# A change to a kernel

A Trainium2 kernel in raw Bass. Each change is traced through the code before it is run; then its result is given, and at the end why.

## The inputs

From the reference program:

~~~python
kernel_name = 'mk_xattn_ffn_d4_seqx_r8_f45ad8'
~~~

The reference program's inputs, by name, type and shape:

~~~text
x: float32 [4, 256, 128]
ctx_1024: float32 [4, 256, 128]
_lenS2: int32 [4]
mask_BxS2_bf1: bool [4, 256]
mask_1x1xSxS2_if1: int32 [1, 1, 256, 256]
L0_xattn_W_q: float32 [128, 128]
L0_xattn_W_k: float32 [128, 128]
L0_xattn_W_v: float32 [128, 128]
L0_xattn_W_o: float32 [128, 128]
L0_ffn_shared_w1: float32 [512, 128]
L0_ffn_shared_b1: float32 [512]
L0_ffn_shared_w2: float32 [128, 512]
L0_ffn_shared_b2: float32 [128]
L0_ffn_router_w: float32 [8, 128]
L0_ffn_router_b: float32 [8]
L0_ffn_spec_w1: float32 [8, 512, 128]
L0_ffn_spec_b1: float32 [8, 512]
L0_ffn_spec_w2: float32 [8, 128, 512]
L0_ffn_spec_b2: float32 [8, 128]
L1_xattn_wq: float32 [128, 128, 8]
L1_xattn_wk: float32 [128, 128, 8]
L1_xattn_wv: float32 [128, 128, 8]
L1_xattn_bu: float32 [128, 8]
L1_xattn_bv: float32 [128, 8]
L1_xattn_wo: float32 [128, 8, 128]
L1_xattn_pos_w: float32 [128, 128]
L1_ffn_g1: float32 [128]
L1_ffn_be1: float32 [128]
L1_ffn_mix_w: float32 [128, 128]
L1_ffn_mix_b: float32 [128]
L1_ffn_g2: float32 [128]
L1_ffn_be2: float32 [128]
L1_ffn_router_w: float32 [128, 8]
L1_ffn_w1: float32 [8, 128, 512]
L1_ffn_b1: float32 [8, 512]
L1_ffn_w2: float32 [8, 512, 128]
L1_ffn_b2: float32 [8, 128]
L2_xattn_w_q: float32 [128, 128]
L2_xattn_w_k: float32 [128, 128]
L2_xattn_w_v: float32 [128, 128]
L2_xattn_w_o: float32 [128, 128]
L2_ffn_Wr: float32 [128, 8]
L2_ffn_W1: float32 [8, 128, 512]
L2_ffn_W2: float32 [8, 512, 128]
L3_xattn_Wq: float32 [128, 128]
L3_xattn_bq: float32 [128]
L3_xattn_Wk: float32 [128, 128]
L3_xattn_bk: float32 [128]
L3_xattn_Wv: float32 [128, 128]
L3_xattn_bv: float32 [128]
L3_xattn_Wo: float32 [128, 128]
L3_xattn_bo: float32 [128]
L3_ffn_wr: float32 [128, 8]
L3_ffn_br: float32 [8]
L3_ffn_w1: float32 [8, 128, 512]
L3_ffn_b1: float32 [8, 512]
L3_ffn_w2: float32 [8, 512, 128]
L3_ffn_b2: float32 [8, 128]
~~~

## The kernel

This version passes the check below. Parts that the changes do not touch are left out, as marked.

~~~python
import concourse.bass as bass
from concourse import mybir
from contextlib import ExitStack
B, S, D = 4, 256, 128
TOK = B * S
NT = TOK // 128
F, E = 512, 8
FC = F // 128
H1 = 8
BH1 = B * H1
POS = 128
WIN = 2 * S - 1
LN_EPS = 1e-5
BIG_NEG = -float(2 ** 30)
L0_NEG = -float(2 ** 32)
L1_NEG = -3.0e38
NARROW = {"a0": (8, 16, 0.25), "a2": (16, 8, float(8 ** -0.5)), "a3": (16, 8, 1.0)}
LAYER_OF = {"a0": 0, "a2": 1, "a3": 2}
PAIRS = ((0, 0), (0, 1), (1, 0), (1, 1), (0, 2), (2, 0))
MASK_ROW = 96
ROWS = {"a0": 128, "a2": 96, "a3": 96}
FFN = {"f0": (9, 2), "f1": (8, 2), "f2": (8, 2), "f3": (8, 1)}
def build(nc, A, out):
# ... lines 24 to 26 left out
    ctx = ExitStack()
    with ctx:
        def sb(name, shape, dt=fp32):
            return ctx.enter_context(nc.sbuf_tensor(name, shape, dt))
        made = {}
        def sem(name):
            if name not in made:
                made[name] = ctx.enter_context(nc.semaphore(name.replace(".", "_")))
            return made[name]
        narrow = {k: B * h for k, (h, _, _) in NARROW.items()}
        COUNTS = {n: [("a0", c("a0")), ("a2", c("a2")), ("a3", c("a3"))] for n, c in {
            **dict.fromkeys(("k", "kt", "v", "va", "q", "qt", "qp"), lambda k: 2), "kp": lambda k: 1,
            **dict.fromkeys(("S", "nm", "e", "T", "pv"), lambda k: narrow[k]),
            "pte": lambda k: narrow[k] - narrow[k] // 4, "pta": lambda k: narrow[k] // 4,
            **dict.fromkeys(("oe", "ot", "att"), lambda k: narrow[k] // 4),
            **dict.fromkeys(("attT", "ate", "out"), lambda k: B)}.items()}
# ... lines 43 to 48 left out
        norms = halves(("a0", "f0", "a1")) + inner(("f1", "f1b", "f1c")) + halves(("a2", "f2", "a3", "f3"))
        COUNTS |= {"mv": [(k, 1) for k in norms], "rstd": [(k, 1) for k in norms], "xn": [(k, 4) for k in norms]}
        turns = halves(("ctx", "a0", "f0", "a1")) + inner(("f1", "f1n")) + halves(("a2", "f2", "a3", "f3"))
        COUNTS |= {n: [(k, 1) for k in turns] for n in ("tr", "nT")}
        COUNTS["x"] = [("a0", B), ("a1", NT), ("a2", B), ("a3", B)]
        def at(key, name, v):
            base = 0
            for k, total in COUNTS[name]:
                if k == key:
                    assert 0 < v <= total, (key, name, v)
                    return sem(name), base + v
                base += total
# ... lines 61 to 69 left out
        x = sb("x_res", [128, NT, D])
        xn = place("xn", 0, [128, NT, D])
        xm = sb("xm", [128, NT, D])
        nT = [place("nT0", 4096, [128, TOK]), sb("nT1", [128, TOK])]
        cx = sb("cx", [128, NT, D])
        cT = sb("cT", [128, TOK])
        W = sb("W", [128, 9, 2 * F])
        aw = sb("aw", [128, 12, D])
        big = sb("big", [128, 18432])
        late = sb("late", [128, 8192])
        P = [place(f"P{i}", 8192 + 2048 * i, [128, 2, S]) for i in range(2)]
        PTs = [place(f"PTs{i}", 12288 + 2048 * i, [128, 2, S]) for i in range(2)]
# ... lines 82 to 89 left out
        QT = sb("QT", [128, TOK])
        KT = sb("KT", [128, TOK])
        Os = [sb("Os0", [128, S]), sb("Os1", [128, S])]
        att = [sb("att0", [128, 2, D]), sb("att1", [128, 2, D])]
        attT = [sb("attT0", [128, S]), sb("attT1", [128, S])]
        rc = sb("rc", [128, 2, 4])
        madd2 = sb("madd2", [128, 2, S], bf16)
        leni = sb("leni", [128, B], i32)
        lenf = sb("lenf", [128, B])
        qpos = sb("qpos", [128, NT])
        qmask = sb("qmask", [128, NT])
        m1u = sb("m1u", [128, 2 * B], u8)
        m1f = sb("m1f", [128, 2 * B])
        m1bh = sb("m1bh", [128, 2, BH1])
        qkb = sb("qkb", [128, 2])
        rows = sb("rows", [128, 7, D])
# ... lines 106 to 108 left out
        b2 = sb("b2", [9, 3, D])
        mixw = sb("mixw", [128, D])
# ... lines 111 to 116 left out
        bub = sb("bub", [128, 2, H1])
        bst = sb("bst", [128, 2, H1])
        r1 = sb("r1", [128, 4])
        r2 = sb("r2", [128, 4])
        keyrow = big[:, 17920:18176]
        combT = KT[0:9, :]
        m2i = xm[:, 0:4, :].rearrange("p t d -> p (t d)").bitcast(i32).rearrange("p (t k) -> p t k", t=2)
        cmp_a, cmp_b = (QT[:, 512 * i:512 * (i + 1)].rearrange("p (t e f) -> p t e f", t=NT, e=E) for i in range(2))
        Qs, Ks = (big[:, 8192 * i:8192 * (i + 1)].bitcast(bf16).rearrange("p (h t) -> p h t", h=16) for i in range(2))
        parts = big[:, 16384:17920].bitcast(bf16).rearrange("p (c t) -> p c t", c=3)
        T1 = big[:, 0:4096].rearrange("p (q n) -> p q n", n=BH1)
        Q1 = [big[:, 4096 + 2048 * i:6144 + 2048 * i].bitcast(bf16).rearrange("p (q n) -> p q n", n=BH1)
              for i in range(3)]
        ST = big[:, 10240:18432].rearrange("p (c n q) -> p c n q", c=2, n=BH1)
        Va = late[:, 0:4096].rearrange("p (t h w) -> p t h w", t=NT, w=32)
        hid = [late[:, 4096 + 2048 * i:6144 + 2048 * i].rearrange("p (c t) -> p c t", c=FC) for i in range(2)]
        PTs.append(late[:, 4096:4608].rearrange("p (c q) -> p c q", c=2))
        wide = late[:, :].rearrange("p (w h m) -> p w h m", w=8, h=H1)
        WQT, WKT, WVT, WO = (wide[:, i] for i in range(4))
        AQK, CVO = WQT, WVT
        WQ = xm
        QF = late[:, 7168:8192].rearrange("p (s t) -> p s t", s=2)
        PWf = QT
        PW = [KT[:, 256 * i:256 * (i + 1)].bitcast(bf16) for i in range(3)]
        QR = [Os[i][:, :] for i in range(2)]
        GT = [att[i][:, 0, :] for i in range(2)]
        nL, nH = (place(n, 4096 * i, [128, TOK], fp32r) for i, n in enumerate(("nL", "nH")))
        wH, wL = ([place(f"{n}{i}", o + 2048 * i, [128, F], fp32r) for i in range(2)] for n, o in (("wH", 8192), ("wL", 12288)))
        scratch = nc.dram_tensor("parts_scratch", [2, 128, 3, TOK], bf16, kind="Internal").ap()
        bank = [ctx.enter_context(nc.psum_tensor(f"bank{i}", [128, 512], fp32)) for i in range(8)]
        M = [6, 7]
        PVB = [4, 5, M[1]]
        def bank_of(name, usual):
            return 7 if name in ("f1.0", "f1n.0") else M[usual]
# ... lines 151 to 157 stand in the diff
        KV_STEP = {"f1": 8, "f2": 5}
        def bias_step(key, hf):
            return 5 if (key, hf) == ("f1", 0) else 3
        AFTER = dict(zip(ORDER, ORDER[1:]))
        SLOTLOAD = {"f0": 1, "f1": 2, "f2": 3, "f3": 4}
        def x_ready(eng, key, hf=1):
            n = len(ORDER) if key == "out" else ORDER.index(key)
            if n == 0:
                eng.wait_ge(sem("ld.x"), 16)
            elif ORDER[n - 1] in FFN:
                eng.wait_ge(*at(ORDER[n - 1], "acc", (hf + 1) * FFN[ORDER[n - 1]][0]))
            elif ORDER[n - 1] == "a1":
# ... lines 170 to 181 stand in the diff
                    sp.wait_ge(*at(prev, "down", FFN[prev][0] + e + 1))
                sp.dma_start(W[:, e, 0:F], A[f"{key}.w1"][e]).then_inc(sem(f"w.slot{e}"), 16)
                sp.dma_start(W[:, e, F:2 * F].rearrange("p (c d) -> p c d", c=FC),
# ... lines 185 to 191 stand in the diff
                     (rw[:, :, :], A["rw"].rearrange("l d e -> d l e")),
                     (b1[:, 0, :], A["f0.b1"]),
                     (b1[:, 1, 0:8 * FC], A["f1.b1"]),
                     (b1[:, 2, 0:8 * FC], A["f3.b1"]),
                     (b2[:, 0, :], A["f0.b2"]), (b2[0:8, 1, :], A["f1.b2"]), (b2[0:8, 2, :], A["f3.b2"]),
                     (mixw[:, :], A["mixw"]),
# ... lines 198 to 204 stand in the diff
                cols = slice(0, TOK) if half is None else slice(512 * half, 512 * (half + 1))
                dst = (Qs, Ks)[side]
                if side:
                    sp.wait_ge(*at(key, "kp", 1))
# ... lines 209 to 215 stand in the diff
                sp.dma_start(scratch[side, :, :, cols], parts[:, :, cols]).then_inc(sem("st.w"), 16)
                sp.wait_ge(sem("st.w"), done)
                src = scratch[side].rearrange("(h i) c t -> i h c t", i=d)
                for r, pair in enumerate(PAIRS):
# ... lines 220 to 225 stand in the diff
                expert("f0", e)
            sp.wait_ge(*at("a0", "pv", narrow["a0"]))
            sp.wait_ge(sem("c.masks"), 1)
            for i, n in enumerate(("wqT", "wkT", "wvT", "wo")):
                sp.dma_start(wide[:, i], A[f"a1.{n}"]).then_inc(sem("ld.wide"), 16)
            sp.dma_start(WQ[:, :, :], A["a1.wq"]).then_inc(sem("ld.wide"), 16)
            sp.wait_ge(*at("f0", "comb", 2))
            sp.dma_start(PWf[:, 0:WIN], A["a1.pos"]).then_inc(sem("ld.pos"), 16)
            for e in range(8):
                expert("f1", e)
            for key, nxt in (("a2", "f2"), ("a3", "f3")):
                stack(key, 1)
                for e in range(8):
                    if e == 4:
                        stack(key, 0, 0)
                    expert(nxt, e)
                stack(key, 0, 1)
            x_ready(sp, "out")
            sp.dma_start(out.rearrange("(t p) d -> p t d", p=128), x[:, :, :]).then_inc(sem("stored"), 16)
            sp.wait_ge(sem("stored"), 16)
        @block.gpsimd
        def _(pool):
            chain = [0]
            def link(ins):
                chain[0] += 1
                ins.then_inc(sem("pool.chain"), 1)
                pool.wait_ge(sem("pool.chain"), chain[0])
            link(pool.memset(ident[:, :], 0.0))
            link(pool.affine_select(out=ident[:, :], in_=ident[:, :], compare_op=ALU.not_equal, fill=1.0, base=0,
                                    pattern=[[-1, 128]], channel_multiplier=1))
# ... lines 256 to 265 stand in the diff
            pool.affine_select(out=lowert[:, :, :], in_=lowert[:, :, :], compare_op=ALU.is_gt, fill=0.0, base=0,
                               pattern=[[1, E], [-1, E]], channel_multiplier=0).then_inc(sem("c.rest"), 1)
            pool.wait_ge(sem("c.rest"), 1)
            link(pool.memset(comb[:, :, :], 1.0))
            pool.memset(Va[:, :, :, :], 0.0).then_inc(sem("c.Va"), 1)
            def layer_norm_rstd(name):
                ts = slice(4 * int(name[-1]), 4 * int(name[-1]) + 4)
                pool.wait_ge(*at(name, "mv", 1))
                link(pool.tensor_scalar(rstd[:, ts], mv[:, ts, 1], LN_EPS, None, ALU.add))
                pool.tensor_tensor(rstd[:, ts], rstd[:, ts], half[:, ts], ALU.pow).then_inc(sem("rstd"), 1)
                pool.wait_ge(*at(name, "rstd", 1))
            for name in norms:
                layer_norm_rstd(name)
                if name == "f1c.1":
# ... lines 280 to 286 stand in the diff
            v = nc.vector
            def link(ins):
                chain[0] += 1
                ins.then_inc(sem("dve.chain"), 1)
                dve.wait_ge(sem("dve.chain"), chain[0])
            def norm_stats(key, hf, src):
                n = norms.index(f"{key}.{hf}")
                if n:
                    dve.wait_ge(*at(norms[n - 1], "xn", 4))
                for t in range(4 * hf, 4 * hf + 4):
                    ins = v.bn_stats(stats[:, t, :], src[:, t, :])
                link(ins)
                for t in range(4 * hf, 4 * hf + 4):
                    ins = v.bn_aggr(mv[:, t, :], stats[:, t, :])
                ins.then_inc(sem("mv"), 1)
            def norm_apply(key, hf, src, dst):
                dve.wait_ge(*at(f"{key}.{hf}", "rstd", 1))
                for t in range(4 * hf, 4 * hf + 4):
                    v.tensor_scalar(dst[:, t, :], src[:, t, :], mv[:, t, 0:1], rstd[:, t:t + 1],
                                    ALU.subtract, ALU.mult).then_inc(sem("xn"), 1)
            def query_parts(key, hf):
                dve.wait_ge(sem("st.w"), 16 * (3 * LAYER_OF[key] + 1))
                dve.wait_ge(*at(key, "qt", hf + 1))
# ... lines 310 to 334 stand in the diff
                link(v.tensor_tensor(f, f, p0, ALU.subtract))
                link(v.tensor_copy(p1, f))
                v.tensor_tensor(p2, f, p1, ALU.subtract).then_inc(sem(done), 1)
            def keys_parts(key):
                n = LAYER_OF[key]
                dve.wait_ge(*at(key, "kt", 2))
                if n:
                    dve.wait_ge(sem("st.w"), 16 * 3 * n)
# ... lines 343 to 349 stand in the diff
                    dve.wait_ge(*at(key, "v", c + 1))
                    src = bank[M[c]][:, :].rearrange("p (t h w) -> p t h w", t=4, w=d)
                    dst = Vk[:, 4 * c:4 * c + 4, :, 0:d]
                    for t in range(4):
                        if key == "a3":
                            ins = v.tensor_tensor(dst[:, t], src[:, t], rows[:, 5, :].rearrange("p (h w) -> p h w", w=d), ALU.add)
                        else:
                            ins = v.tensor_copy(dst[:, t], src[:, t])
                    ins.then_inc(sem("va"), 1)
            def attention(key):
                H, d, _ = NARROW[key]
# ... lines 361 to 372 stand in the diff
                def evacuate(i):
                    dve.wait_ge(*at(key, "T", i + 1))
                    if i >= 3:
                        dve.wait_ge(*at(key, "pv", i - 2))
                    v.tensor_copy(PTs[i % 3][:, :, :], bank[2 + i % 2][:, :].rearrange("p (c q) -> p c q", c=2))\
                        .then_inc(sem("pte"), 1)
                def normalise(g):
                    b, j = g // G, g % G
                    src = bank[PVB[g % 3]][:, 256:512].rearrange("p (t h w) -> p t h w", t=2, w=32)
                    dve.wait_ge(*at(key, "ot", g + 1))
                    if g:
                        dve.wait_ge(*at(key, "att", g))
                    link(v.reciprocal(rc[:, :, :], src[:, :, :, d]))
                    if key == "a0":
                        link(v.tensor_tensor(rc[:, :, :], rc[:, :, :],
                                             qmask[:, 2 * b:2 * b + 2].unsqueeze(2).broadcast_to([128, 2, 4]), ALU.mult))
                    for t in range(2):
                        if t == 0 and b >= 2 and j == 0:
                            dve.wait_ge(*at(key, "attT", b - 1))
                        ins = v.tensor_tensor(att[b % 2][:, t, 4 * d * j:4 * d * (j + 1)].rearrange("p (h w) -> p h w", w=d),
                                              src[:, t, :, 0:d], rc[:, t, :].unsqueeze(2).broadcast_to([128, 4, d]), ALU.mult)
                    ins.then_inc(sem("att"), 1)
                def residual(b):
                    dve.wait_ge(*at(key, "out", b + 1))
                    xs = x[:, 2 * b:2 * b + 2, :]
                    ins = v.tensor_tensor(xs, xs, bank[M[0]][:, 0:256].rearrange("p (t d) -> p t d", t=2), ALU.add)
                    if key == "a3":
# ... lines 400 to 402 left out
                for i in range(n + 17):
                    if i < n:
                        dve.wait_ge(*at(key, "S", i + 1))
# ... lines 406 to 411 left out
                    if i >= H + 12 and (i - H - 12) % H == 0 and (i - H - 12) // H < B:
# ... lines 413 to 425 left out
            def split_input(key, hf):
# ... lines 427 to 429 left out
                v.tensor_tensor(nL[:, cols], nT[1][:, cols], nH[:, cols].bitcast(fp32), ALU.subtract).then_inc(sem("np"), 1)
            def split_weights(key, u):
# ... lines 432 to 441 left out
                v.tensor_tensor(wL[u % 2][:, :], W[:, e, 0:F], wH[u % 2][:, :].bitcast(fp32), ALU.subtract).then_inc(sem("wp"), 1)
            def router(key, hf):
# ... lines 444 to 451 left out
                if key in ("f0", "f3"):
                    r = int(key == "f3")
                    v.tensor_tensor(lgh, src, rb[:, r:r + 1, :].broadcast_to([128, 4, E]), ALU.add).then_inc(sem("lgc"), 1)
# ... lines 455 to 457 left out
                if keep == 2:
                    link(v.tensor_reduce(tmaxh, lgh, AX.X, ALU.max))
                    v.tensor_tensor(exh, lgh, tmaxh.unsqueeze(2).broadcast_to([128, 4, E]), ALU.subtract).then_inc(sem("d"), 1)
                other = lgh.unsqueeze(2).broadcast_to([128, 4, E, E])
                own = lgh.unsqueeze(3).broadcast_to([128, 4, E, E])
                v.tensor_tensor(ca, other, own, ALU.is_gt)
                link(v.tensor_tensor(cb, other, own, ALU.is_equal))
                link(v.tensor_tensor(cb, cb, lowert[:, :, :].unsqueeze(1).broadcast_to([128, 4, E, E]), ALU.mult))
                link(v.tensor_tensor(ca, ca, cb, ALU.add))
                link(v.tensor_reduce(selh, ca, AX.X, ALU.add))
                if keep == 1:
                    v.tensor_scalar(combh, selh, float(keep), None, ALU.is_lt).then_inc(sem("comb"), 1)
                    return
                link(v.tensor_scalar(selh, selh, float(keep), None, ALU.is_lt))
# ... lines 472 to 474 left out
                link(v.tensor_tensor(selh, selh, exh, ALU.mult))
# ... lines 476 to 478 left out
                v.tensor_tensor(combh, selh, tsumh.unsqueeze(2).broadcast_to([128, 4, E]), ALU.mult).then_inc(sem("comb"), 1)
            def position_windows():
                dve.wait_ge(sem("ld.pos"), 16)
# ... lines 482 to 484 left out
                link(v.tensor_tensor(res, pw, PW[0][:, 0:WIN], ALU.subtract))
                link(v.tensor_copy(PW[1][:, 0:WIN], res))
                v.tensor_tensor(PW[2][:, 0:WIN], res, PW[1][:, 0:WIN], ALU.subtract).then_inc(sem("a1.pw"), 1)
            def ffn(key):
# ... lines 489 to 500 left out
                for u in range(2 * nE):
# ... lines 502 to 516 left out
                    for i in range(4):
                        t = 4 * hf + i
                        ins = v.scalar_tensor_tensor(x[:, t, :], bank[4 + u % 2][:, 128 * i:128 * (i + 1)], comb[:, t, e:e + 1],
                                                     x[:, t, :], ALU.mult, ALU.add)
# ... lines 521 to 529 left out
                    if u == KV_STEP.get(key, 99) + 1:
                        keys_parts(NEXT[key])
                    if u == KV_STEP.get(key, 99) + 2:
                        values(NEXT[key])
# ... lines 534 to 540 left out
            def wide_attention():
# ... lines 542 to 544 left out
                for qh in range(2):
                    for h in range(H1):
                        k = qh * H1 + h
                        dve.wait_ge(sem("a1.qf"), k + 1)
                        parts = [q.rearrange("p q (b h) -> p b q h", h=H1)[:, :, :, h] for q in Q1]
                        qs = QF[:, k % 2, :].rearrange("p (b q) -> p b q", b=B)
                        rs = P[k % 2][:, :, :].rearrange("p c (b q) -> p (c b) q", q=128)
                        link(v.tensor_tensor(rs, qs, parts[0], ALU.subtract))
                        link(v.tensor_copy(parts[1], rs))
                        v.tensor_tensor(parts[2], rs, parts[1], ALU.subtract).then_inc(sem("a1.q"), 1)
                    for u in range(16):
                        n = qh * 16 + u
                        qb, c = divmod(u, 2)
                        dve.wait_ge(sem("a1.S"), n + 1)
                        if u == 0 and qh:
                            dve.wait_ge(sem("a1.T0"), 32)
                        v.tensor_tensor(ST[:, c, :, 16 * qb:16 * qb + 16].rearrange("p n q -> p q n"),
                                        bank[n % 4][:, :].rearrange("p (q n) -> p q n", n=BH1),
                                        m1bh[:, c:c + 1, :].broadcast_to([128, 16, BH1]), ALU.add).then_inc(sem("a1.st"), 1)
                    def head_max(i):
                        dve.wait_ge(sem("a1.T0"), i + 1)
                        v.tensor_reduce(r1[:, i % 4:i % 4 + 1], bank[i % 2][:, 0:256], AX.X, ALU.max, negate=True)\
                            .then_inc(sem("a1.nm"), 1)
                    def head_scale(i):
# ... lines 569 to 571 left out
                        v.tensor_scalar(p, p, r2[:, i % 4:i % 4 + 1], None, ALU.mult).then_inc(sem("a1.p"), 1)
# ... lines 573 to 578 left out
                    for i in range(32 + 5):
# ... lines 580 to 585 left out
                        if i >= 11 + 1 and (i - 12) % 8 == 0 and (i - 12) // 8 < B:
# ... lines 587 to 592 left out
            def inner_layer(hf, stage):
# ... lines 594 to 601 left out
                elif stage == 2:
                    norm_apply("f1b", hf, xn, xm)
                    dve.wait_ge(*at(f"f1b.{hf}", "xn", 4))
                    link(v.tensor_tensor(xm[:, ts, :], xm[:, ts, :], row(0, 4), ALU.mult))
# ... lines 606 to 616 left out
                elif stage == 4:
                    norm_apply("f1c", hf, xm, xn)
                    dve.wait_ge(*at(f"f1c.{hf}", "xn", 4))
                    link(v.tensor_tensor(xn[:, ts, :], xn[:, ts, :], row(3, 4), ALU.mult))
                    v.tensor_tensor(xn[:, ts, :], xn[:, ts, :], row(4, 4), ALU.add).then_inc(sem("f1.n2"), 1)
            for key in ORDER:
                if key in NARROW:
                    attention(key)
                elif key == "a1":
                    wide_attention()
                else:
                    ffn(key)
        @block.scalar
        def _(act):
            a = nc.scalar
            def copy_T(key, hf, dst):
                act.wait_ge(*at(f"{key}.{hf}", "tr", 1))
                a.activation(dst[:, 512 * hf:512 * (hf + 1)], bank[bank_of(f"{key}.{hf}", hf if key == "ctx" else 0)][:, :], ACT.Copy).then_inc(sem("nT"), 1)
            def queries(key, hf):
                scale = NARROW[key][2]
                act.wait_ge(*at(key, "q", hf + 1))
                qt = QT[:, 512 * hf:512 * (hf + 1)]
                if key == "a3":
                    ins = a.activation(qt, bank[M[1 - hf]][:, :], ACT.Identity, bias=qkb[:, 0:1])
                else:
                    ins = a.activation(qt, bank[M[1 - hf]][:, :], ACT.Copy, scale=scale)
                ins.then_inc(sem("qt"), 1)
            def router(key, hf):
                if FFN[key][1] == 2:
                    act.wait_ge(*at(key, "d", hf + 1))
                    exh = ex[:, 4 * hf:4 * hf + 4, :]
# ... lines 648 to 654 stand in the diff
                    kt = KT[:, 512 * c:512 * (c + 1)]
                    if key == "a3":
                        ins = a.activation(kt, bank[M[c]][:, :], ACT.Identity, bias=qkb[:, 1:2])
                    else:
                        ins = a.activation(kt, bank[M[c]][:, :], ACT.Copy)
                    ins.then_inc(sem("kt"), 1)
            def attention(key):
                H, d, scale = NARROW[key]
                n = B * H
                if key == "a0":
                    project(key)
                    copy_T(key, 0, nT[0])
                    queries(key, 0)
                ffn_key = AFTER[key]
                for i in range(n + 17):
                    if i < n:
                        act.wait_ge(*at(key, "nm", i + 1))
                        if i >= 2:
                            act.wait_ge(*at(key, "T", i - 1))
                        for t in range(2):
                            ins = a.activation(P[i % 2][:, t, :], bank[i % 2][:, 256 * t:256 * (t + 1)], ACT.Exp,
                                               bias=negmax[:, i % 4, t:t + 1])
                        ins.then_inc(sem("e"), 1)
                    if 2 <= i <= n + 1 and on_act(i - 2):
                        act.wait_ge(*at(key, "T", i - 1))
                        if i >= 5:
# ... lines 681 to 685 left out
                        act.wait_ge(*at(key, "pv", 4 * g + 4))
                        if g >= 2:
                            act.wait_ge(*at(key, "ot", g - 1))
                        a.activation(Os[g % 2][:, :], bank[PVB[g % 3]][:, 0:256], ACT.Copy).then_inc(sem("oe"), 1)
                    if i >= H + 10 and (i - H - 10) % H == 0 and (i - H - 10) // H < B:
                        b = (i - H - 10) // H
                        act.wait_ge(*at(key, "attT", b + 1))
                        if b >= 2:
                            act.wait_ge(*at(key, "out", b - 1))
                        a.activation(attT[b % 2][:, :], bank[6][:, 0:256], ACT.Copy).then_inc(sem("ate"), 1)
                    if i == 5:
                        copy_T(key, 1, nT[0])
                    if i == 7:
                        queries(key, 1)
                    if i == 2 * H + 17:
                        copy_T(ffn_key, 0, nT[1])
                    if i == 2 * H + 18:
                        router(ffn_key, 0)
            def wide_weights(i):
                act.wait_ge(sem("a1.pre"), i + 1)
                if i < 4:
                    dst = (AQK, CVO)[i // 2][:, 4 * (i % 2):4 * (i % 2) + 4, :]
                    ins = a.activation(dst, bank[M[i % 2]][:, :].rearrange("p (h m) -> p h m", h=4), ACT.Copy)
                else:
                    ins = a.activation(bst[:, 0, :], bank[M[0]][:, 0:H1], ACT.Copy, scale=float(D) ** -0.5)
                ins.then_inc(sem("a1.w"), 1)
# ... lines 712 to 717 stand in the diff
                    hf, e = divmod(u, nE)
                    for c in range(FC):
                        act.wait_ge(*at(key, "up", FC * u + c + 1))
                        if c == 0 and u >= 2:
                            act.wait_ge(*at(key, "down", u - 1))
                        dst = hid[u % 2][:, c, :]
                        if bi is None:
                            ins = a.activation(dst, bank[c][:, :], func)
                        else:
                            ins = a.activation(dst, bank[c][:, :], func, bias=b1[:, bi, FC * e + c:FC * e + c + 1])
                        ins.then_inc(sem("h"), 1)
                    if key == "f1":
                        if u == 0:
                            router(key, 0)
                        if u == 3:
                            copy_T("f1", 1, nT[0])
                        if u == 6:
                            copy_T("f1n", 1, nT[1])
                    elif u == 2:
                        copy_T(key, 1, nT[1])
                    if u == (7 if key == "f1" else 3):
                        router(key, 1)
                    if e == bias_step(key, hf) + 1 and key != "f2":
                        act.wait_ge(*at(key, "cT", hf + 1))
                        a.activation(combT[0:nE, 512 * hf:512 * (hf + 1)], bank[M[1]][0:nE, :], ACT.Copy)\
                            .then_inc(sem("cTe"), 1)
                    if key == "f0" and 6 <= u < 11:
# ... lines 745 to 751 left out
            def wide_attention():
                scale = float(D) ** -0.5
                act.wait_ge(sem("a1.w"), 5)
                copy_T("a1", 1, nT[0])
                for qh in range(2):
                    for m in range(2 * H1):
                        h = m % H1
                        act.wait_ge(sem("a1.t"), 2 * H1 * qh + m + 1)
                        src = bank[4 + m % 4][:, :].rearrange("p (b q) -> p b q", b=B)
                        if m < H1:
                            k = qh * H1 + h
                            if k >= 2:
                                act.wait_ge(sem("a1.q"), k - 1)
                            if m == 0 and qh:
                                act.wait_ge(sem("a1.S"), 16)
                            a.activation(QF[:, k % 2, :], bank[4 + m % 4][:, :], ACT.Identity,
                                         bias=bst[:, 1, h:h + 1], scale=scale)
                            a.activation(Q1[0].rearrange("p q (b h) -> p b q h", h=H1)[:, :, :, h], src, ACT.Identity,
                                         bias=bst[:, 1, h:h + 1], scale=scale).then_inc(sem("a1.qf"), 1)
                        else:
                            a.activation(T1.rearrange("p q (b h) -> p b q h", h=H1)[:, :, :, h], src, ACT.Identity,
                                         bias=bst[:, 0, h:h + 1], scale=scale).then_inc(sem("a1.te"), 1)
                    i0 = qh * 32
                    for j in range(33):
                        i = i0 + j
                        if j < 32:
# ... lines 778 to 782 left out
                            a.activation(P[i % 2][:, 0, :], bank[i % 2][:, 0:256], ACT.Exp, bias=r1[:, i % 4:i % 4 + 1],
# ... lines 784 to 802 left out
        def _(pe):
# ... lines 804 to 809 left out
            def turn(key, hf, src, ready):
                k = bank_of(f"{key}.{hf}", hf if key == "ctx" else 0)
# ... lines 812 to 820 left out
            def queries(key, hf):
                pe.wait_ge(*at(f"{key}.{hf}", "nT", 1))
                dst = take(M[1 - hf])
                mm(dst[:, :], aw[:, 4 * LAYER_OF[key], :], nT[0][:, 512 * hf:512 * (hf + 1)], start=True, stop=True).then_inc(sem("q"), 1)
                reader[M[1 - hf]] = at(key, "qt", hf + 1)
            def logits(key, hf):
                nTk = nT[1]
                pe.wait_ge(sem("ld.small"), SMALL)
# ... lines 829 to 837 left out
            turn("ctx", 0, cx, lambda t: (sem("ld.ctx"), 16))
            turn("ctx", 1, cx, lambda t: (sem("ld.ctx"), 16))
            pe.wait_ge(sem("ld.aw"), 16)
            pe.wait_ge(*at("ctx.1", "nT", 1))
            def keys(key):
                w = 4 * LAYER_OF[key]
                for c in range(2):
                    dst = take(M[c])
                    mm(dst[:, :], aw[:, w + 1, :], cT[:, 512 * c:512 * (c + 1)], start=True, stop=True).then_inc(sem("k"), 1)
                    reader[M[c]] = at(key, "kt", c + 1)
            def values(key):
                w = 4 * LAYER_OF[key]
                for c in range(2):
                    dst = take(M[c])
                    for i in range(4):
                        t = 4 * c + i
                        ins = mm(dst[:, 128 * i:128 * (i + 1)], cT[:, 128 * t:128 * (t + 1)], aw[:, w + 2, :], start=True, stop=True)
                    ins.then_inc(sem("v"), 1)
                    reader[M[c]] = at(key, "va", c + 1)
            def attention(key):
                H, d, _ = NARROW[key]
                G = H // 4
                n = B * H
                w = 4 * LAYER_OF[key]
                R = ROWS[key]
                if key == "a0":
                    keys(key)
                    values(key)
                    turn_norm(key, 0)
# ... lines 867 to 873 stand in the diff
                        pe.wait_ge(sem(f"st.q{b // 2}"), 16 * len(PAIRS) * (LAYER_OF[key] + 1))
                    dst = take(i % 2)
                    for t in range(2):
                        o = dst[:, 256 * t:256 * (t + 1)]
                        ins = mm(o, Qs[0:R, h, S * b + 128 * t:S * b + 128 * (t + 1)], Ks[0:R, h, S * b:S * (b + 1)],
                                 start=True, stop=key != "a2")
                        if key == "a2":
                            ins = mm(o, identb[:, :], madd2[:, t, :], start=False, stop=True)
                    ins.then_inc(sem("S"), 1)
                    reader[i % 2] = at(key, "e", i + 1)
                def transpose_p(i):
                    pe.wait_ge(*at(key, "e", i + 1))
                    dst = take(2 + i % 2)
                    for c in range(2):
                        for t in range(2):
                            ins = tr(dst[:, 256 * c + 128 * t:256 * c + 128 * (t + 1)], P[i % 2][:, t, 128 * c:128 * (c + 1)], ident[:, :])
                    ins.then_inc(sem("T"), 1)
                    reader[2 + i % 2] = probs_in_sbuf(key, i)
                def probs_v(i):
                    b, h = divmod(i, H)
                    g, j = divmod(i, 4)
                    pe.wait_ge(*probs_in_sbuf(key, i))
                    if i == 0:
                        pe.wait_ge(*at(key, "va", 2))
                    dst = take(PVB[g % 3]) if j == 0 else bank[PVB[g % 3]]
                    for c in range(2):
                        ins = mm(dst[32 * j:32 * (j + 1), 0:256], Va[:, 2 * b + c, h, :], PTs[i % 3][:, c, :],
# ... lines 901 to 915 left out
                def out_project(b):
                    pe.wait_ge(*at(key, "ate", b + 1))
                    dst = take(M[0])
                    for t in range(2):
                        ins = mm(dst[:, 128 * t:128 * (t + 1)], attT[b % 2][:, 128 * t:128 * (t + 1)], aw[:, w + 3, :], start=True, stop=True)
                    ins.then_inc(sem("out"), 1)
                    reader[M[0]] = at(key, "x", b + 1)
                for i in range(n + 17):
# ... lines 924 to 931 left out
                    if i >= H + 9 and (i - H - 9) % H == 0 and (i - H - 9) // H < B:
                        out_transpose((i - H - 9) // H)
                    if i >= H + 11 and (i - H - 11) % H == 0 and (i - H - 11) // H < B:
# ... lines 935 to 943 left out
            def wide_weights(i):
                pe.wait_ge(sem("ld.wide"), 16 * 5)
# ... lines 946 to 951 left out
                else:
                    for h in range(H1):
                        ins = mm(dst[:, h:h + 1], WKT[:, h, :], bub[:, 0, h:h + 1], start=True, stop=True)
                ins.then_inc(sem("a1.pre"), 1)
                reader[M[i % 2]] = (sem("a1.w"), i + 1)
            def ffn(key, nTk):
# ... lines 958 to 999 left out
                for u in range(2 * nE):
# ... lines 1001 to 1018 left out
                    if u == KV_STEP.get(key, 99) + 1:
                        values(NEXT[key])
# ... lines 1021 to 1038 left out
            def wide_attention():
                turn_norm("a1", 1)
                pe.wait_ge(*at("a1.1", "nT", 1))
                xq = nT[0][:, :].rearrange("p (b s q) -> p b s q", b=B, s=2)
                for qh in range(2):
                    for m in range(2 * H1):
                        h = m % H1
                        k = qh * H1 + h
                        kb = 4 + m % 4
                        dst = take(kb)
                        mm(dst[:, :].rearrange("p (b q) -> p b q", b=B), (WQ, AQK)[m // H1][:, h, :], xq[:, :, qh, :],
                           start=True, stop=True).then_inc(sem("a1.t"), 1)
                        reader[kb] = (sem("a1.te" if m >= H1 else "a1.qf"), k + 1)
                    pe.wait_ge(sem("a1.te"), 8 * (qh + 1))
                    def content(u):
# ... lines 1054 to 1056 left out
                        for b in range(B):
                            mm(dst[:, :, H1 * b:H1 * (b + 1)], cT[:, S * b + 128 * c:S * b + 128 * (c + 1)],
                               T1[:, 16 * qb:16 * qb + 16, H1 * b:H1 * (b + 1)], start=b == 0, stop=False, skip_group_check=True)
# ... lines 1060 to 1063 left out
                    for u in range(16):
# ... lines 1065 to 1069 left out
                        for qi in range(16):
                            off = S - 1 - (128 * qh + 16 * qb + qi) + 128 * c
# ... lines 1072 to 1074 left out
                        ins.then_inc(sem("a1.S"), 1)
                        reader[n % 4] = (sem("a1.st"), n + 1)
                    pe.wait_ge(sem("a1.st"), 16 * (qh + 1))
                    def scores_q(i, j):
                        b, h = divmod(j, H1)
# ... lines 1080 to 1091 left out
                    def probs_ctx(i, j):
                        b = j // H1
# ... lines 1094 to 1099 left out
                    def out_head(i, j):
                        b, h = divmod(j, H1)
                        pe.wait_ge(sem("a1.g"), i + 1)
                        dst = take(out_bank(qh, b)) if h == 0 else bank[out_bank(qh, b)]
                        mm(dst[:, 0:128], GT[i % 2], CVO[:, h, :], start=h == 0, stop=h == H1 - 1).then_inc(sem("a1.o"), 1)
                        if h == H1 - 1:
                            reader[out_bank(qh, b)] = at("a1", "x", B * qh + b + 1)
# ... lines 1107 to 1127 left out
def kernel(**inputs):
# ... lines 1129 to 1133 left out
    row = np.arange(WIN) - (S - 1) + POS // 2
    row = np.clip(np.where(row < 0, row + POS, row), 0, POS - 1)
    cols = lambda a: np.ascontiguousarray(a.reshape(-1, 128).T)
    aw = []
    for n in ("L0_xattn_W_", "L2_xattn_w_", "L3_xattn_W"):
        aw += [T(g[n + s]) for s in "qkvo"]
    a = {
        "x": g["x"].reshape(TOK, D), "ctx": g["ctx_1024"].reshape(TOK, D), "lens": g["_lenS2"],
        "mask1": np.ascontiguousarray(g["mask_BxS2_bf1"].reshape(2 * B, 128).T).view(np.uint8),
        "mask2": g["mask_1x1xSxS2_if1"].reshape(S, S),
        "aw": np.stack(aw),
        "qkb": T(np.stack([g["L3_xattn_bq"], g["L3_xattn_bk"]])),
        "rows": np.stack([g["L1_ffn_g1"], g["L1_ffn_be1"], g["L1_ffn_mix_b"], g["L1_ffn_g2"], g["L1_ffn_be2"],
# ... lines 1147 to 1168 left out
    o = nc.dram_tensor("out_x", (TOK, D), mybir.dt.float32, kind="ExternalOutput").ap()
    build(nc, handles, o)
    r = run_bass_kernel_spmd(nc, [arrays], core_ids=[0])
    return r.results[0]["out_x"].reshape(B, S, D)
~~~

## The check

Each version is built for the chip and then run in the instruction-level simulator with its race detector on. The run must end, and the outputs must be finite and agree with the reference within bounds. A version can fail by a data race, a semaphore race, a deadlock, NaN or inf, wrong values, a read of memory that it has not written, or a refusal by the build. The simulator fills memory that was never written with NaN and refuses most reads of bytes that still belong to an earlier tile.

## Change 1, to the kernel above

~~~diff
--- before.py
+++ after.py
@@ -151,7 +151,7 @@
         def out_bank(qh, b):
             return 6 if qh else 6 + b % 2
         block = ctx.enter_context(nc.Block())
-        SMALL = 16 * 16
+        SMALL = 16 * 15
         nexp = lambda key: FFN[key][0]
         ORDER = ["a0", "f0", "a1", "f1", "a2", "f2", "a3", "f3"]
         NEXT = {"f1": "a2", "f2": "a3"}
@@ -170,12 +170,12 @@
                 eng.wait_ge(*at("a1", "x", B + 2 * (hf + 1)))
             else:
                 eng.wait_ge(*at(ORDER[n - 1], "x", 2 * (hf + 1)))
-        loads = {"ld.ctx": 16, "ld.x": 16, "ld.aw": 16, "ld.small": 16 * 18}
         @block.sync
         def _(sp):
             sp.dma_start(cx[:, :, :], A["ctx"].rearrange("(t p) d -> p t d", p=128)).then_inc(sem("ld.ctx"), 16)
+            sp.dma_start(aw[:, 0:4, :], A["aw"][0:4].rearrange("w i o -> i w o")).then_inc(sem("ld.aw"), 16)
             sp.dma_start(x[:, :, :], A["x"].rearrange("(t p) d -> p t d", p=128)).then_inc(sem("ld.x"), 16)
-            sp.dma_start(aw[:, :, :], A["aw"].rearrange("w i o -> i w o")).then_inc(sem("ld.aw"), 16)
+            sp.dma_start(leni[:, :], bass.AP(A["lens"].tensor, 0, [[0, 128], [1, B]])).then_inc(sem("ld.lens"), 16)
             def expert(key, e):
                 prev = {"f1": "f0", "f2": "f1", "f3": "f2"}.get(key)
                 if prev and e < FFN[prev][0]:
@@ -185,7 +185,6 @@
                              A[f"{key}.w2"][e].rearrange("(c p) d -> p c d", p=128)).then_inc(sem(f"w.slot{e}"), 16)
             small = [(m2i[:, :, :], A["mask2"].rearrange("(t p) k -> p t k", p=128)),
                      (m1u[:, :], A["mask1"]),
-                     (leni[:, :], bass.AP(A["lens"].tensor, 0, [[0, 128], [1, B]])),
                      (qkb[:, :], A["qkb"]),
                      (rows[:, :, :], bass.AP(A["rows"].tensor, 0, [[0, 128], [D, 7], [1, D]])),
                      (rb[:, :, :], bass.AP(A["rb"].tensor, 0, [[0, 128], [E, 2], [1, E]])),
@@ -198,7 +197,7 @@
                      (bub[:, 0, :], A["bu"]), (bub[:, 1, :], A["bv"])]
             for dst, src in small:
                 sp.dma_start(dst, src).then_inc(sem("ld.small"), 16)
-            loads["ld.small"] = 16 * len(small)
+            sp.dma_start(aw[:, 4:12, :], A["aw"][4:12].rearrange("w i o -> i w o")).then_inc(sem("ld.aw"), 16)
             def stack(key, side, half=None):
                 H, d, _ = NARROW[key]
                 n = LAYER_OF[key]
@@ -209,7 +208,7 @@
                     if key == "a3":
                         sp.wait_ge(*at("a2", "S", narrow["a2"]))
                     elif key == "a2":
-                        sp.wait_ge(sem("c.zero"), 2)
+                        sp.wait_ge(sem("c.zero"), 1)
                 else:
                     sp.wait_ge(*at(key, "qp", half + 1))
                 done = 16 * (3 * n + (1 if side else 2 + half))
@@ -220,6 +219,9 @@
                     sp.dma_start(dst[r * d:(r + 1) * d, 0:H, cols], src[:, :, pair[side], cols])\
                       .then_inc(sem("st.k" if side else f"st.q{half}"), 16)
             stack("a0", 1)
+            sp.wait_ge(sem("c.maskrow"), 1)
+            sp.dma_start(Ks[MASK_ROW:MASK_ROW + 1, 1:8, :], Ks[MASK_ROW:MASK_ROW + 1, 0:1, :].broadcast_to([1, 7, TOK]))\
+              .then_inc(sem("ld.mask"), 16)
             stack("a0", 0, 0)
             stack("a0", 0, 1)
             for e in range(9):
@@ -256,10 +258,9 @@
             pool.tensor_copy(identb[:, :], ident[:, :]).then_inc(sem("c.ident"), 1)
             pool.wait_ge(sem("c.ident"), 1)
             link(pool.memset(half[:, :], -0.5))
-            link(pool.memset(Qs[96:128, 0:8, :], 0.0))
-            pool.memset(Ks[96:128, 0:8, :], 0.0).then_inc(sem("c.zero"), 1)
-            pool.wait_ge(sem("c.zero"), 1)
-            link(pool.iota(keyrow[:, :], pattern=[[1, S]], base=0, channel_multiplier=0, allow_small_or_imprecise_dtypes=True))
+            pool.iota(keyrow[:, :], pattern=[[1, S]], base=0, channel_multiplier=0, allow_small_or_imprecise_dtypes=True)\
+                .then_inc(sem("c.keyrow"), 1)
+            pool.wait_ge(sem("c.keyrow"), 1)
             link(pool.iota(qpos[:, :].rearrange("p (b t) -> p b t", t=2), pattern=[[0, B], [128, 2]], base=0,
                            channel_multiplier=1, allow_small_or_imprecise_dtypes=True))
             link(pool.memset(lowert[:, :, :], 1.0))
@@ -280,7 +281,7 @@
                     pool.wait_ge(sem("a1.o"), 2 * BH1)
                     link(pool.memset(Va[:, :, :, :], 0.0))
                     pool.memset(big[:, 0:16384], 0.0).then_inc(sem("c.zero"), 1)
-                    pool.wait_ge(sem("c.zero"), 2)
+                    pool.wait_ge(sem("c.zero"), 1)
         @block.vector
         def _(dve):
             chain = [0]
@@ -310,25 +311,30 @@
                 split(QT, slice(512 * hf, 512 * (hf + 1)), "qp")
             def row(i, n=NT):
                 return rows[:, i:i + 1, :].broadcast_to([128, n, D])
-            dve.wait_ge(sem("ld.small"), SMALL)
-            dve.wait_ge(sem("c.rest"), 1)
-            v.tensor_scalar(madd2[:, :, :], m2i[:, :, :], 0.0, BIG_NEG, ALU.is_equal, ALU.mult)
-            link(v.tensor_copy(lenf[:, :], leni[:, :]))
-            dve.wait_ge(sem("c.zero"), 1)
-            v.memset(Qs[MASK_ROW:MASK_ROW + 1, 0:8, :], 1.0)
-            for b in range(B):
+            def mask_row():
+                dve.wait_ge(sem("ld.lens"), 16)
+                dve.wait_ge(sem("c.keyrow"), 1)
+                link(v.tensor_copy(lenf[:, :], leni[:, :]))
                 r = MASK_ROW
-                v.tensor_scalar(Ks[r:r + 1, 0:8, S * b:S * (b + 1)], keyrow[r:r + 1, :].unsqueeze(1).broadcast_to([1, 8, S]),
-                                lenf[r:r + 1, b:b + 1], L0_NEG, ALU.is_ge, ALU.mult)
-                v.tensor_scalar(qmask[:, 2 * b:2 * b + 2], qpos[:, 2 * b:2 * b + 2], lenf[:, b:b + 1], None, ALU.is_lt)
-            link(v.tensor_copy(m1f[:, :], m1u[:, :]))
-            link(v.tensor_scalar(m1f[:, :], m1f[:, :], 1.0, -L1_NEG, ALU.subtract, ALU.mult))
-            for c in range(2):
-                ins = v.tensor_copy(m1bh[:, c, :].rearrange("p (b h) -> p b h", h=H1),
-                                    m1f[:, :].rearrange("p (b c) -> p b c", c=2)[:, :, c:c + 1].broadcast_to([128, B, H1]))
-            link(v.tensor_scalar(bst[:, 1, :], bub[:, 1, :], float(D) ** -0.5, None, ALU.mult))
-            ins = v.memset(r1[:, :], 0.0)
-            ins.then_inc(sem("c.masks"), 1)
+                for b in range(B):
+                    ins = v.tensor_scalar(Ks[r:r + 1, 0, S * b:S * (b + 1)], keyrow[r:r + 1, :], lenf[r:r + 1, b:b + 1], L0_NEG,
+                                          ALU.is_ge, ALU.mult)
+                ins.then_inc(sem("c.maskrow"), 1)
+            def masks():
+                dve.wait_ge(sem("ld.small"), SMALL)
+                dve.wait_ge(sem("c.rest"), 1)
+                v.tensor_scalar(madd2[:, :, :], m2i[:, :, :], 0.0, BIG_NEG, ALU.is_equal, ALU.mult)
+                for b in range(B):
+                    v.tensor_scalar(qmask[:, 2 * b:2 * b + 2], qpos[:, 2 * b:2 * b + 2], lenf[:, b:b + 1], None, ALU.is_lt)
+                link(v.tensor_copy(m1f[:, :], m1u[:, :]))
+                link(v.tensor_scalar(m1f[:, :], m1f[:, :], 1.0, -L1_NEG, ALU.subtract, ALU.mult))
+                for c in range(2):
+                    v.tensor_copy(m1bh[:, c, :].rearrange("p (b h) -> p b h", h=H1),
+                                  m1f[:, :].rearrange("p (b c) -> p b c", c=2)[:, :, c:c + 1].broadcast_to([128, B, H1]))
+                link(v.tensor_scalar(bst[:, 1, :], bub[:, 1, :], float(D) ** -0.5, None, ALU.mult))
+                v.memset(r1[:, :], 0.0).then_inc(sem("c.masks"), 1)
+            v.memset(Qs[96:128, 0:8, :], 1.0).then_inc(sem("c.rows"), 1)
+            link(v.memset(Ks[96:128, 0:8, :], 0.0))
             def split(src, cols, done):
                 f, (p0, p1, p2) = src[:, cols], (parts[:, c, cols] for c in range(3))
                 link(v.tensor_copy(p0, f))
@@ -343,7 +349,7 @@
                 split(KT, slice(0, TOK), "kp")
             def values(key):
                 H, d, _ = NARROW[key]
-                dve.wait_ge(*((sem("c.Va"), 1) if key == "a0" else (sem("c.zero"), 2)))
+                dve.wait_ge(*((sem("c.Va"), 1) if key == "a0" else (sem("c.zero"), 1)))
                 Vk = Va[:, :, 0:H, :]
                 v.memset(Vk[:, :, :, d:d + 1], 1.0)
                 for c in range(2):
@@ -361,12 +367,14 @@
                 G = H // 4
                 n = B * H
                 if key == "a0":
-                    keys_parts(key)
-                    values(key)
                     x_ready(dve, key, 0)
                     norm_stats(key, 0, x)
+                    keys_parts(key)
                     norm_apply(key, 0, x, xn)
+                    mask_row()
+                    values(key)
                     query_parts(key, 0)
+                    masks()
                 x_ready(dve, key, 1)
                 norm_stats(key, 1, x)
                 ffn_key = AFTER[key]
@@ -648,7 +656,6 @@
                     a.activation(exh, exh, ACT.Exp).then_inc(sem("ex"), 1)
             copy_T("ctx", 0, cT)
             copy_T("ctx", 1, cT)
-            act.wait_ge(sem("ld.small"), SMALL)
             def project(key):
                 for c in range(2):
                     act.wait_ge(*at(key, "k", c + 1))
@@ -712,6 +719,7 @@
             def ffn(key, nTk):
                 nE, keep = FFN[key]
                 bi = {"f0": 0, "f1": 1, "f3": 2}.get(key)
+                act.wait_ge(sem("ld.small"), SMALL)
                 func = {"f0": ACT.Gelu_apprx_tanh, "f1": ACT.Silu, "f2": ACT.Relu, "f3": ACT.Gelu}[key]
                 nxt = AFTER.get(key)
                 for u in range(2 * nE):
@@ -867,7 +875,12 @@
                     queries(key, 0)
                 ffn_key = AFTER[key]
                 pe.wait_ge(sem("st.k"), 16 * len(PAIRS) * (LAYER_OF[key] + 1))
-                pe.wait_ge(sem("c.masks"), 1)
+                if key == "a0":
+                    pe.wait_ge(sem("c.rows"), 1)
+                    pe.wait_ge(sem("ld.mask"), 16)
+                    pe.wait_ge(sem("ld.aw"), 32)
+                else:
+                    pe.wait_ge(sem("c.masks"), 1)
                 def scores(i):
                     b, h = divmod(i, H)
                     if h == 0 and b % 2 == 0:
~~~

### Trace

1. The hunks in diff order:
   - `SMALL` goes from 256 to 240.
   - The `loads` dict is dropped.
   - `aw` is loaded in two DMAs, both on `ld.aw`: `aw[:, 0:4]` before `x`, and `aw[:, 4:12]` after the small loads.
   - `leni` moves out of `small` to its own semaphore `ld.lens`.
   - The `c.zero` targets of 2 become 1 (SP stack, Pool, DVE `values`).
   - A new DMA copies row 96 of `Ks` from head 0 to heads 1..7 and increments `ld.mask`.
   - Pool loses its two memsets of rows 96..127 and signals `c.keyrow`.
   - DVE splits the mask setup into `mask_row()` and `masks()`, and memsets `Qs`/`Ks` rows 96..127 itself (`c.rows`).
   - The a0 prologue on DVE is reordered.
   - ACT moves its `ld.small` wait into `ffn`.
   - PE waits on `c.rows`, `ld.mask` and `ld.aw` 32 for a0, and on `c.masks` for the other layers.

2. Does 240 match the small loads? The passing constant of 256 means 16 entries. One entry, `leni`, is removed, so 15 × 16 = 240. Every reader waits for the full total, so a partial mixture of increments cannot meet that wait early. This closes. The `loads` dict has no printed reader.

3. The two `aw` loads. SP issues `ctx`, then `sp.dma_start(aw[:, 0:4, :], ...).then_inc(sem("ld.aw"), 16)`, then `x`, `leni`, the 15 small loads, and `sp.dma_start(aw[:, 4:12, :], ...).then_inc(sem("ld.aw"), 16)`. No `sp.wait_ge` stands between the first and the last. `for dst, src in small:` only starts DMAs, so both `aw` DMAs can be in flight together.

   The PE line `pe.wait_ge(sem("ld.aw"), 16)` is unchanged and stands before `keys("a0")`. It is the wait that covers the reads of `aw[:, w + 1, :]`, `aw[:, w + 2, :]` and, in `queries`, `aw[:, 0, :]`. The value after both loads is 32.

4. Can the wait for 16 be met by the wrong increments? The Trainium skill's DMA page says a DMA posts its 16 as separate increments from up to 16 engines that finish independently. It says completion is not FIFO per issuing engine, and that a wait can pass early when two DMAs in flight share one semaphore.

   As an example, 12 engines finish the first load and 4 engines finish their part of the second. The count is then 16, while the first load still lacks 4 engines' partitions of `aw[:, 0:4]`. Within one SDMA engine, the strongly ordered increment of the later DMA does follow the earlier data. Across engines nothing holds, and the count does not tell which engine posted.

5. Does something else order the second load after PE's wait? SP would have to wait on something that PE signals after that wait, directly or through other engines. The first printed SP wait after the small loads is in `stack("a0", 1)`: `sp.wait_ge(*at(key, "kp", 1))`. That comes after the second `aw` load has been issued. The later `pe.wait_ge(sem("ld.aw"), 32)` does cover both loads, but it stands after `keys`, `values` and the first `queries`. Nothing orders the second increment against the wait for 16. The suspicion stands.

6. The same test on neighbouring shared semaphores. `st.w` is incremented and then waited for on SP at `done` before the next write, so only one DMA at a time is in flight. `st.q{half}` has one semaphore per half and a wait for all six pairs. `ld.wide` is awaited at 16 * 5, its total. `ld.lens` and `ld.mask` have one DMA each. Only `ld.aw` has a partial wait with two DMAs in flight.

7. The mask row. DVE memsets `Ks[96:128, 0:8, :]` under `link`, so the zeros are complete before `mask_row()` writes `Ks[96, 0, :]`. `mask_row` waits for `ld.lens` 16 and `c.keyrow` 1, and links `lenf`. `keyrow` is `big[17920:18176]`, clear of `parts` (16384..17919) and of `Ks` (8192..16383). All operands of the tensor_scalar start on partition 96, one quadrant.

   The last of the four writes carries `c.maskrow`. The three before it run on the same in-order engine. SP waits for `c.maskrow` before the copy, source head 0 and destination heads 1..7 do not overlap, and PE waits `ld.mask` 16. The a0 stack writes 6 × 16 = 96 rows, 0..95, so it does not meet rows 96..127. This closes.

8. The `Qs` rows. DVE now writes 1.0 to all of rows 96..127. With `ROWS["a0"] = 128`, the products in rows 97..127 are 1.0 × 0 from `Ks`, and row 96 adds the mask. The values match the former layout in effect. PE waits `c.rows`, and `Ks` zeros precede `c.maskrow` by `link`, hence precede `ld.mask`. This closes.

9. Is there a cycle? DVE runs `norm_stats` (x), `keys_parts` (kt), `norm_apply` (rstd from Pool), `mask_row`, `values`, `query_parts`, `masks`. SP needs `kp`, then `c.maskrow`, then `qp`, in the order in which DVE makes them. `query_parts` needs `st.w` 16, which the key stack on SP gives before its mask wait, and `qt`, which needs PE's `turn_norm` and ACT's `copy_T`. PE's `values` needs `M` banks freed by `kt`. The turn after it needs `va`, which DVE gives before `query_parts`. `masks()` waits for small loads issued long before. No cycle shows.

10. `c.zero`. The only remaining increment is the Pool one in the `f1c.1` branch, so a target of 1 is right for a2 and a3. `c.Va` still guards a0.

11. The moved ACT wait. Before `ffn`, ACT in a0 uses `negmax` and the copies, and `qkb` only for a3. `ffn` waits `SMALL` before `b1` is read. This closes. `qmask` and `madd2` are written in `masks()` on DVE before normalise, and a2 on PE waits `c.masks`.

12. Weighing. The one fault is `ld.aw`: two unordered DMAs increment it while PE waits for half of the total. That is a wait which different increments can meet, and it exists on every schedule because no wait separates the issues. It can also let PE read `aw[:, 0:4]` before it has landed, but the semaphore itself is the first thing a detector meets. The forecast is a failure by a semaphore race on `ld.aw` at PE's first wait for 16.

Verdict before the run: it fails with a semaphore race (chance of passing: 10 in 100).

### Result

The version failed with a semaphore race.

~~~text
SemaphoreRace: SP (I-83) increments semaphore 101:ld_aw from 16 to 32 and is not ordered after PE (I-5724)'s wait for it >= 16, which can be met by SP (I-65) (incremented it to 16) and also by this update: on hardware the wait may pass after either.
~~~

## Trying a fix

Steps 3 to 5 found this fault. SP I-83 is the `aw[:, 4:12, :]` load, SP I-65 the `aw[:, 0:4, :]` load, and PE I-5724 the wait for 16. The second load needs its own semaphore, and PE's wait for 32 must follow it.

~~~diff
--- before.py
+++ after.py
@@ -198,5 +198,5 @@
             for dst, src in small:
                 sp.dma_start(dst, src).then_inc(sem("ld.small"), 16)
-            sp.dma_start(aw[:, 4:12, :], A["aw"][4:12].rearrange("w i o -> i w o")).then_inc(sem("ld.aw"), 16)
+            sp.dma_start(aw[:, 4:12, :], A["aw"][4:12].rearrange("w i o -> i w o")).then_inc(sem("ld.awrest"), 16)
             def stack(key, side, half=None):
                 H, d, _ = NARROW[key]
@@ -879,5 +879,5 @@
                     pe.wait_ge(sem("c.rows"), 1)
                     pe.wait_ge(sem("ld.mask"), 16)
-                    pe.wait_ge(sem("ld.aw"), 32)
+                    pe.wait_ge(sem("ld.awrest"), 16)
                 else:
                     pe.wait_ge(sem("c.masks"), 1)
~~~

Only the first load now raises `ld.aw`, so the wait for 16 means that `aw[:, 0:4, :]` has landed. PE waits for `ld.awrest` before any a2 or a3 weights are read. The patch adds one semaphore, which should fit. A left-out wait on `ld.aw` for 32 would now hang, and the reordered mask setup could hide a second race; the trace found neither. Chance of passing: 87 in 100.

The patched version passed the check.

The pass confirms that a separate semaphore removes the race and that no left-out wait still needs 32 on `ld.aw`; the patched version was not run on a chip. The patch cures the fault. It adds no wait on SP, so both loads may still be in flight, and gives up no part of the change; its cost is one more semaphore. A separate semaphore was not the only way: a wait on SP for `ld.aw` 16 before the second load would also have ordered its increments, but would have kept the two loads apart. The mask and reordering hunks passed together, and no run tested them alone.

## Why change 1 failed

A wait for 16 proves that the first load has landed only if every increment of the other load is ordered after that wait, or after all 16 increments of the first load. Here the second load's increments were ordered after neither. Before the change one DMA was the only increment of `ld.aw`, so nothing else could meet the wait.

A chip can be harmed. The rule is the one that step 4 takes from the Trainium skill's DMA page, which also reports stale reads observed on trn2 and asks for one semaphore per in-flight slot. PE could multiply by parts of `aw[:, 0:4, :]` that have not landed.

The trace in hindsight. The forecast was right. Steps 3 to 5 decided it, and step 12 holds as well: it foresaw a semaphore race at PE's wait for half of the total.

The patched version keeps the mask row, the `Qs` ones, the new `c.zero` targets and the a0 order, so its pass supports steps 2 and 7 to 11 in the simulator. Step 9's absence of a cycle leaned partly on left-out lines, such as `turn_norm`.

To carry over. When one DMA load is split into two on the same semaphore, check every wait for less than the new total. Either the second load is issued after that wait has passed or after the first load's full count has arrived, or the wait is raised to the new total, or each load needs its own semaphore.
